# Routing weights evacuated through the scalar engine, second-half activation move shifted to the scalar engine, and weight staging overlaid on the FFN work buffers

A Trainium2 kernel in raw Bass, reviewed for correctness before it was run.

## The reference

~~~python
import numpy as np
import jax
import jax.numpy as jnp
def _softmax(x, axis=-1):
    return jax.nn.softmax(x, axis=axis)
def _gelu(x):
    return jax.nn.gelu(x, approximate=True)
def _silu(x):
    return jax.nn.silu(x)
def _sigmoid(x):
    return jax.nn.sigmoid(x)
def _layernorm(x, axis=-1, eps=1e-05):
    m = jnp.mean(x, axis=axis, keepdims=True)
    v = jnp.var(x, axis=axis, keepdims=True)
    return (x - m) / jnp.sqrt(v + eps)
def _scatter_add(tgt, idx, src, axis=0):
    return tgt.at[idx].add(src)
def _segment_sum(src, seg, n):
    return jax.ops.segment_sum(src, seg, n)
kernel_name = 'mk_sandwich_d1_jaxref_r8_f753cc'
def setup_inputs(seed: int=0):
    np.random.seed(seed)
    _w = jnp.asarray
    def _L0_attn_setup():
        import jax, jax.numpy as jnp
        import numpy as np
        B, T, IN_DIM, EMB = (8, 256, 128, 128)
        NEG_INF = -1e+30
        key = jax.random.key(seed)
        ks = jax.random.split(key, 7)
        s = 1.0 / np.sqrt(IN_DIM)
        return {'x': jax.random.normal(ks[0], (B, T, IN_DIM), dtype=jnp.float32), 'Wq': jax.random.normal(ks[1], (IN_DIM, EMB), dtype=jnp.float32) * s, 'bq': jax.random.normal(ks[2], (EMB,), dtype=jnp.float32) * 0.01, 'Wk': jax.random.normal(ks[3], (IN_DIM, EMB), dtype=jnp.float32) * s, 'bk': jax.random.normal(ks[4], (EMB,), dtype=jnp.float32) * 0.01, 'Wv': jax.random.normal(ks[5], (IN_DIM, EMB), dtype=jnp.float32) * s, 'bv': jax.random.normal(ks[6], (EMB,), dtype=jnp.float32) * 0.01}
    _L0_attn_in = _L0_attn_setup()
    def _L0_ffn_setup():
        import jax, jax.numpy as jnp
        import numpy as np
        HIDDEN = 128
        N_EXPERTS = 8
        TOP_K = 2
        INTER = 176
        N_SHARED = 2
        SCALE = 1.0
        key = jax.random.key(seed)
        ks = jax.random.split(key, 9)
        s_h = 1.0 / np.sqrt(HIDDEN)
        s_i = 1.0 / np.sqrt(INTER)
        x = jax.random.normal(ks[0], (2, 256, HIDDEN), dtype=jnp.float32)
        gate_w = jax.random.uniform(ks[1], (N_EXPERTS, HIDDEN), jnp.float32, -s_h, s_h)
        wg = jax.random.uniform(ks[2], (N_EXPERTS, HIDDEN, INTER), jnp.float32, -s_h, s_h)
        wu = jax.random.uniform(ks[3], (N_EXPERTS, HIDDEN, INTER), jnp.float32, -s_h, s_h)
        wd = jax.random.uniform(ks[4], (N_EXPERTS, INTER, HIDDEN), jnp.float32, -s_i, s_i)
        si = INTER * N_SHARED
        s_si = 1.0 / np.sqrt(si)
        swg = jax.random.uniform(ks[5], (HIDDEN, si), jnp.float32, -s_h, s_h)
        swu = jax.random.uniform(ks[6], (HIDDEN, si), jnp.float32, -s_h, s_h)
        swd = jax.random.uniform(ks[7], (si, HIDDEN), jnp.float32, -s_si, s_si)
        return {'x': x, 'gate_w': gate_w, 'wg': wg, 'wu': wu, 'wd': wd, 'swg': swg, 'swu': swu, 'swd': swd}
    _L0_ffn_in = _L0_ffn_setup()
    _d = {'L0_attn_x': _L0_attn_in['x'], 'L0_attn_Wq': _L0_attn_in['Wq'], 'L0_attn_bq': _L0_attn_in['bq'], 'L0_attn_Wk': _L0_attn_in['Wk'], 'L0_attn_bk': _L0_attn_in['bk'], 'L0_attn_Wv': _L0_attn_in['Wv'], 'L0_attn_bv': _L0_attn_in['bv'], 'L0_ffn_gate_w': _L0_ffn_in['gate_w'], 'L0_ffn_wg': _L0_ffn_in['wg'], 'L0_ffn_wu': _L0_ffn_in['wu'], 'L0_ffn_wd': _L0_ffn_in['wd'], 'L0_ffn_swg': _L0_ffn_in['swg'], 'L0_ffn_swu': _L0_ffn_in['swu'], 'L0_ffn_swd': _L0_ffn_in['swd']}
    _x0 = _d['L0_attn_x']
    _d['L0_attn_x'] = jax.random.normal(jax.random.fold_in(jax.random.key(seed), 1), (4, 1024, 128), dtype=_x0.dtype)
    del _x0
    return _d
def reference(L0_attn_x, L0_attn_Wq, L0_attn_bq, L0_attn_Wk, L0_attn_bk, L0_attn_Wv, L0_attn_bv, L0_ffn_gate_w, L0_ffn_wg, L0_ffn_wu, L0_ffn_wd, L0_ffn_swg, L0_ffn_swu, L0_ffn_swd):
    def _L0_attn_ref(x, Wq, bq, Wk, bk, Wv, bv):
        import jax, jax.numpy as jnp
        import numpy as np
        B, T, IN_DIM, EMB = (8, 256, 128, 128)
        NEG_INF = -1e+30
        q = x @ Wq + bq
        k = x @ Wk + bk
        v = x @ Wv + bv
        scale = jnp.asarray(EMB, x.dtype) ** 0.5
        scores = jnp.einsum('btd,bsd->bts', q, k) / scale
        Tq = scores.shape[-2]
        causal = jnp.tril(jnp.ones((Tq, Tq), dtype=bool))
        scores = jnp.where(causal, scores, jnp.asarray(NEG_INF, scores.dtype))
        m = jnp.max(scores, axis=(-2, -1), keepdims=True)
        e = jnp.exp(scores - m)
        w = e / jnp.sum(e, axis=(-2, -1), keepdims=True)
        return jnp.einsum('bts,bsd->btd', w, v)
    def _L0_ffn_ref(x, gate_w, wg, wu, wd, swg, swu, swd):
        import jax, jax.numpy as jnp
        import numpy as np
        HIDDEN = 128
        N_EXPERTS = 8
        TOP_K = 2
        INTER = 176
        N_SHARED = 2
        SCALE = 1.0
        B, S, H = x.shape
        xf = x.reshape(-1, H)
        T = xf.shape[0]
        logits = xf.astype(jnp.float32) @ gate_w.astype(jnp.float32).T
        scores = jax.nn.softmax(logits, axis=-1)
        topw, topi = jax.lax.top_k(scores, TOP_K)
        denom = topw.sum(axis=-1, keepdims=True) + 1e-20
        topw = topw / denom * SCALE
        wdense = jnp.zeros((T, N_EXPERTS), jnp.float32).at[jnp.arange(T)[:, None], topi].set(topw)
        hg = jnp.einsum('th,ehi->eti', xf, wg)
        hu = jnp.einsum('th,ehi->eti', xf, wu)
        eo = jnp.einsum('eti,eih->eth', jax.nn.silu(hg) * hu, wd)
        y = jnp.einsum('te,eth->th', wdense, eo)
        shared = jax.nn.silu(xf @ swg) * (xf @ swu) @ swd
        return (y + shared).reshape(B, S, H)
    x = L0_attn_x
    x = x + _layernorm(_L0_attn_ref(_layernorm(x, axis=-1), L0_attn_Wq, L0_attn_bq, L0_attn_Wk, L0_attn_bk, L0_attn_Wv, L0_attn_bv), axis=-1)
    x = x + _layernorm(_L0_ffn_ref(_layernorm(x, axis=-1), L0_ffn_gate_w, L0_ffn_wg, L0_ffn_wu, L0_ffn_wd, L0_ffn_swg, L0_ffn_swu, L0_ffn_swd), axis=-1)
    return x
_drawn_inputs = setup_inputs
def setup_inputs(seed=0):
    import zlib
    import numpy as np
    out = dict(_drawn_inputs(seed))
    spreads = {}
    factors = {'L0_attn_bq': 23.945, 'L0_attn_bk': 32.13, 'L0_attn_bv': 2.696}
    for name, (base, spread) in spreads.items():
        noise = np.random.default_rng([zlib.crc32(name.encode()), seed]).standard_normal(out[name].shape)
        drawn = base * np.exp(spread * noise) if base else spread * noise
        out[name] = jnp.asarray(drawn.astype(out[name].dtype))
    for name, factor in factors.items():
        out[name] = (out[name] * factor).astype(out[name].dtype)
    return out
~~~

## The kernel before

This version passed the check below.

Parts that the change does not touch are left out, as marked.

~~~python
from contextlib import ExitStack
import numpy as np
import concourse.bass as bass
from concourse import mybir
P = 128
NB, T, D = 4, 1024, 128
NT = T // P
HALF = 512
NH = T // HALF
TPH = HALF // P
NE, I, NS = 8, 176, 2
ROUTED, SHARED = NE * I, NS * I
FF = ROUTED + SHARED
NR = ROUTED // P
NC = -(-FF // P)
LASTC = FF - (NC - 1) * P
STEPS = NH * NC
ROUTED_STEPS = NH * NR
LAG_W, LAG_H, LAG_D = 1, 2, 4
SCORES_AT = 6
RING = 4
EPS = 1e-5
SCALE = float(D) ** -0.5
NEG = -1e30
UNITS = [(h, j) for h in range(NH) for j in range(TPH * (h + 1))]
NU = len(UNITS)
UNIT_COL = [max(0, P * j - HALF * h) for h, j in UNITS]
UNIT_AT = [sum(HALF - c for c in UNIT_COL[:u]) for u in range(NU)]
E_COLS = sum(HALF - c for c in UNIT_COL)
F32 = mybir.dt.float32
F32R = mybir.dt.float32r
BF16 = mybir.dt.bfloat16
ALU = mybir.AluOpType
ACT = mybir.ActivationFunctionType
AX = mybir.AxisListType
def rows(c):
    return LASTC if c == NC - 1 else P
def wb_count(k):
    return (k // NC) * NR + min(k % NC + 1, NR)
def sandwich(nc, x, Wq, bq, Wk, bk, Wv, bv, gate_w, wg, wu, wd, swg, swu, swd, out):
    ctx = ExitStack()
    with ctx:
        def sb(name, shape, dt=F32):
            return ctx.enter_context(nc.sbuf_tensor(name, shape, dt))
        def sem(name):
            return ctx.enter_context(nc.semaphore(name))
        ident = sb("ident", [P, P])
        identb = sb("identb", [P, P], BF16)
        ones = sb("ones", [P, P])
        maskb = sb("maskb", [P, P], BF16)
        before = sb("before", [P, NE, NE])
        neg_half = sb("neg_half", [P, NT])
        sel_two = sb("sel_two", [2 * NE, 2, ROUTED], BF16)
        sel = sb("sel", [2 * NE, ROUTED], F32R)
        Wqk_s = sb("Wqk_s", [P, 2, P])
        WqkT = sb("WqkT", [P, 2, P])
        Wv_s = sb("Wv_s", [P, P])
        bqk = sb("bqk", [P, 2])
        bq_rep = sb("bq_rep", [P, P])
        bv_b = sb("bv_b", [P, P])
        gw_s = sb("gw_s", [NE, P])
        A_h, A_l = sb("A_h", [P, P], F32R), sb("A_l", [P, P], F32R)
        wkbq_rep = sb("wkbq_rep", [P, P])
        wqbk = sb("wqbk", [P, 1])
        bqbk = sb("bqbk", [P, 1])
        gwT_s = sb("gwT_s", [P, NE])
        Wg_s, Wu_s, Wd_s = sb("Wg_s", [P, FF]), sb("Wu_s", [P, FF]), sb("Wd_s", [P, NC, P])
        Wg_h, Wg_l = sb("Wg_h", [P, FF], F32R), sb("Wg_l", [P, FF], F32R)
        Wu_h, Wu_l = sb("Wu_h", [P, FF], F32R), sb("Wu_l", [P, FF], F32R)
        Wd_h, Wd_l = sb("Wd_h", [P, NC, P], F32R), sb("Wd_l", [P, NC, P], F32R)
        X = sb("X", [P, NB, NT, P])
        Y = sb("Y", [P, NT, P])
        YT_h, YT_l = sb("YT_h", [P, T], F32R), sb("YT_l", [P, T], F32R)
        KK_h, KK_l = sb("KK_h", [P, T], F32R), sb("KK_l", [P, T], F32R)
        V = sb("V", [P, NT, P])
        VP = sb("VP", [P, NU, P])
        E = sb("E", [P, E_COLS])
        OT = sb("OT", [P, T])
        Y2_h, Y2_l = sb("Y2_h", [P, T], F32R), sb("Y2_l", [P, T], F32R)
        st = sb("st", [P, NT, 6])
        mu, dif, vs = sb("mu", [P, NT]), sb("dif", [P, NT]), sb("vs", [P, NT])
        ve = sb("ve", [P, NT])
# ... lines 83 to 94 left out
        ez = sb("ez", [P, 1])
        scratch = sb("scratch", [P, 1])
        gmax = sb("gmax", [P, NT])
        lg = sb("lg", [P, NT, NE])
        eg = sb("eg", [P, NT, NE])
        gsum = sb("gsum", [P, NT])
        grec = sb("grec", [P, NT])
        pg = sb("pg", [P, NT, NE])
        cmp_gt = sb("cmp_gt", [P, NT, NE, NE])
        cmp_eq = sb("cmp_eq", [P, NT, NE, NE])
        rank = sb("rank", [P, NT, NE])
        wsel = sb("wsel", [P, NT, NE])
        wn = sb("wn", [P, NT, NE])
        whl = sb("whl", [P, NT, 2, NE], F32R)
        wT = sb("wT", [2 * NE, T], F32R)
        S = sb("S", [P, 2, HALF])
        TU = sb("TU", [P, 2, HALF])
        H = sb("H", [P, RING, HALF])
        H_h, H_l = sb("H_h", [P, RING, HALF], F32R), sb("H_l", [P, RING, HALF], F32R)
        OF = sb("OF", [P, HALF])
        fst = sb("fst", [P, TPH, 6])
        fmu, fdif, fvs = sb("fmu", [P, TPH]), sb("fdif", [P, TPH]), sb("fvs", [P, TPH])
        fve = sb("fve", [P, TPH])
        frs = sb("frs", [P, TPH])
        FX = sb("FX", [P, TPH, P])
        def bank(name):
            return ctx.enter_context(nc.psum_tensor(name, [P, HALF], F32))
        SC = [bank("SC0"), bank("SC1")]
        GB, UB = [bank("GB0"), bank("GB1")], [bank("UB0"), bank("UB1")]
        WB, DB = bank("WB"), bank("DB")
        def score_banks(b):
            return 6 if isinstance(b, int) and b == 0 else 2
        def score_bank(b, u):
            return (SC + GB + UB)[u % score_banks(b)]
        x_loaded = sem("x_loaded")
        small_loaded = sem("small_loaded")
# ... lines 131 to 176 left out
        y2hi = sem("y2hi")
        y2lo = sem("y2lo")
        gate_ps = sem("gate_ps")
        lg_ready = sem("lg_ready")
        gexp = sem("gexp")
        whl_ready = sem("whl_ready")
        wT_ps = sem("wT_ps")
        wT_ready = sem("wT_ready")
        y2_moved = sem("y2_moved")
        gate_step = sem("gate_step")
        ties_ready = sem("ties_ready")
        prep_step = sem("prep_step")
        g_ps = sem("g_ps")
        u_ps = sem("u_ps")
        wb_ps = sem("wb_ps")
        d_ps = sem("d_ps")
        s_ready = sem("s_ready")
        u_used = sem("u_used")
        h_ready = sem("h_ready")
        hi_ready = sem("hi_ready")
        lo_ready = sem("lo_ready")
        fo_ev = sem("fo_ev")
        f_step = sem("f_step")
        fT_ps = sem("fT_ps")
        var4 = sem("var4")
        pow4 = sem("pow4")
        f_centred = sem("f_centred")
        c_products = sem("c_products")
        o_centred = sem("o_centred")
        out_ready = sem("out_ready")
        dve_step = sem("dve_step")
        def narrow(dst, ah, al, b):
            nc.tensor.matmul(dst, ah.bitcast(F32), b, start=True, stop=False)
            return nc.tensor.matmul(dst, al.bitcast(F32), b, start=False, stop=True)
        def split3(pe, out_ap, wh, wl, xh, xl):
            nc.tensor.matmul(out_ap, wh, xh, start=True, stop=False)
            nc.tensor.matmul(out_ap, wh, xl, start=False, stop=False)
            return nc.tensor.matmul(out_ap, wl, xh, start=False, stop=True)
        block = ctx.enter_context(nc.Block())
        @block.sync
        def _(sp):
# ... lines 218 to 226 left out
            sp.dma_start(bv_b[:, :], bv.rearrange("(o d) -> o d", o=1).to_broadcast([P, P])
                         ).then_inc(small_loaded, 16)
            rt = slice(0, ROUTED)
            sh = slice(ROUTED, FF)
            sp.dma_start(Wg_s[:, rt].rearrange("p (e i) -> p e i", e=NE),
                         wg.rearrange("e h i -> h e i")).then_inc(wg_loaded, 16)
            sp.dma_start(Wg_s[:, sh], swg).then_inc(wg_loaded, 16)
            sp.dma_start(Wu_s[:, rt].rearrange("p (e i) -> p e i", e=NE),
                         wu.rearrange("e h i -> h e i")).then_inc(wu_loaded, 16)
            sp.dma_start(Wu_s[:, sh], swu).then_inc(wu_loaded, 16)
            sp.dma_start(Wd_s[:, 0:NR, :], wd.rearrange("e i h -> (e i) h").rearrange("(c p) h -> p c h", p=P)
                         ).then_inc(wd_loaded, 16)
            full = NC - 1 - NR
            sp.dma_start(Wd_s[:, NR:NC - 1, :], swd[0:full * P, :].rearrange("(c p) h -> p c h", p=P)
                         ).then_inc(wd_loaded, 16)
            sp.dma_start(Wd_s[0:LASTC, NC - 1, :], swd[full * P:SHARED, :]).then_inc(wd_loaded, 16)
            for b in range(1, NB):
                sp.wait_ge(x_loaded, 16 * b)
# ... lines 245 to 251 left out
        def _(pool):
# ... lines 253 to 304 left out
            pool.wait_ge(wg_loaded, 32)
            split(Wg_h[:, :], Wg_l[:, :], Wg_s[:, :]).then_inc(wgu_split, 1)
            pool.wait_ge(wu_loaded, 32)
            split(Wu_h[:, :], Wu_l[:, :], Wu_s[:, :]).then_inc(wgu_split, 1)
            pow_attention(0, 0)
            pow_ln2(0, 0)
# ... lines 311 to 320 left out
            def lower(f, k, first):
                r = rows(k % NC)
                pool.wait_ge(h_ready, f * STEPS + k + 1)
                pool.wait_ge(hi_ready, f * STEPS + k + 1)
                if k >= RING or not first:
                    pool.wait_ge(d_ps, f * STEPS + k + 1 - RING)
                q = k % RING
                nc.gpsimd.tensor_tensor(H_l[0:r, q, :], H[0:r, q, :], H_h[0:r, q, :].bitcast(F32),
# ... lines 329 to 368 left out
        def _(pe):
# ... lines 370 to 392 left out
            def keys(b, h):
                c = slice(h * HALF, (h + 1) * HALF)
                pe.wait_ge(ylo, NH * b + h + 1)
                split3(pe, SC[h][:, :], A_h[:, :], A_l[:, :], YT_h[:, c], YT_l[:, c]).then_inc(kk_ps, 1)
            def values(b, h):
                pe.wait_ge(klo, NH * b + h + 1)
# ... lines 399 to 452 left out
            def y2T(b, h, alone=False):
                if h == 1 and not alone:
                    pe.wait_ge(f_centred, NH * (b - 1))
                pe.wait_ge(y2_ready, NH * b + h + 1)
                transposes(SC[h], lambda t: Y[:, h * TPH + t, :]).then_inc(y2T_ps, 1)
            def gate(b):
                pe.wait_ge(y2lo, NH * (b + 1))
                for t in range(NT):
                    yh, yl = (Y2_h, Y2_l) if t < TPH else (YT_h, YT_l)
                    c = slice(t * P, (t + 1) * P)
                    last = narrow(SC[0][:, NE * t:NE * (t + 1)], yh[:, c], yl[:, c], gwT_s[:, :])
                last.then_inc(gate_ps, 1)
            def weightsT(b, h, alone=False, last=False):
                if h == 0 and not alone:
                    pe.wait_ge(f_centred, NH * (b - 1) + 1)
                if h == 1 and not last:
                    pe.wait_ge(v_ev, NH * (b + 1) + 1)
                if h == 1 and last:
                    pe.wait_ge(klo, NH * (b + 1) + 1)
                pe.wait_ge(whl_ready, NH * b + h + 1)
# ... lines 473 to 477 left out
            def projections(f, k, first):
                g, c = divmod(k, NC)
                r = rows(c)
                ic = slice(c * P, c * P + r)
                tok = slice(g * HALF, (g + 1) * HALF)
                if k == 0:
                    pe.wait_ge(y2lo, NH * f + 1)
                if k == NC:
                    pe.wait_ge(y2_moved, f + 1)
                if k >= 2 or not first:
                    pe.wait_ge(s_ready, f * STEPS + k - 1)
                split3(pe, GB[k % 2][0:r, :], Wg_h[:, ic], Wg_l[:, ic], Y2_h[:, tok], Y2_l[:, tok]).then_inc(g_ps, 1)
                if k >= 2 and (k - 2) % NC < NR:
                    pe.wait_ge(u_used, f * ROUTED_STEPS + wb_count(k - 2))
                elif k >= 2 or not first:
                    pe.wait_ge(h_ready, f * STEPS + k - 1)
                split3(pe, UB[k % 2][0:r, :], Wu_h[:, ic], Wu_l[:, ic], Y2_h[:, tok], Y2_l[:, tok]).then_inc(u_ps, 1)
            def weights(f, k, first):
                g, c = divmod(k, NC)
                if c >= NR:
                    return
                if c == 0:
                    pe.wait_ge(wT_ready, NH * f + g + 1)
                if k > 0 or not first:
                    before_it = k if c else k - (NC - NR)
                    pe.wait_ge(h_ready, f * STEPS + before_it)
                nc.tensor.matmul(WB[:, :], sel[:, c * P:(c + 1) * P], wT[:, g * HALF:(g + 1) * HALF],
                                 start=True, stop=True).then_inc(wb_ps, 1)
            def down(f, k, first):
                c, r = k % NC, rows(k % NC)
                if c == 0 and (k > 0 or not first):
                    pe.wait_ge(fo_ev, NH * f + k // NC)
                pe.wait_ge(lo_ready, f * STEPS + k + 1)
                for i, (w, hh) in enumerate([(Wd_h, H_h), (Wd_h, H_l), (Wd_l, H_h)]):
                    last = nc.tensor.matmul(DB[:, :], w[0:r, c, :], hh[0:r, k % RING, :],
                                            start=c == 0 and i == 0, stop=c == NC - 1 and i == 2)
                last.then_inc(d_ps, 1)
            def fT(f, g, b=None):
                if b is not None and g == 1:
                    pe.wait_ge(o_centred, NH * b + 1)
                if b is not None and g == 0:
                    pe.wait_ge(y2lo, NH * (b + 1))
                if b is None and g == 1:
                    pe.wait_ge(wT_ready, NH * (f + 1) + 1 if f < NB - 1 else NH * NB)
                if b is None and g == 0:
                    pe.wait_ge(f_centred, NH * f)
                pe.wait_ge(fo_ev, NH * f + g + 1)
                transposes(SC[1], lambda t: OF[:, t * P:(t + 1) * P]).then_inc(fT_ps, 1)
            def body(b, first, last=False):
                f = b - 1
                for k in range(STEPS):
                    if last or k not in (SCORES_AT + 1, SCORES_AT + 2):
                        projections(f, k, first)
                        if k >= LAG_W:
                            weights(f, k - LAG_W, first)
                        if k >= LAG_D and (last or k != SCORES_AT + 3):
                            down(f, k - LAG_D, first)
                        elif k < LAG_D and not first:
                            down(f - 1, STEPS + k - LAG_D, False)
                    if k == 13 and not first:
                        fT(f - 1, 1, None if last else b)
                    if k == 20:
                        fT(f, 0, None if last else b)
                    if k == 3:
                        weightsT(f, 1, last=last)
# ... lines 543 to 550 left out
                    if k == 5:
                        values(b, 1)
                    if k == SCORES_AT:
                        scores(b, 0)
                        scores(b, 1)
                        projections(f, k + 1, first)
                        scores(b, 2)
                        weights(f, k, first)
                        scores(b, 3)
                        down(f, k + 1 - LAG_D, first)
# ... lines 561 to 563 left out
                        scores(b, 6)
                        weights(f, k + 1, first)
                        scores(b, 7)
                        down(f, k + 2 - LAG_D, first)
# ... lines 568 to 573 left out
                        max_all(b)
                    if k == SCORES_AT + 1:
                        sum_all(b)
                        attend(b, 0, 0, TPH)
                    if k == SCORES_AT + 2:
                        attend(b, 1, 0, 2)
                    if k == SCORES_AT + 3:
                        attend(b, 1, 2, TPH)
                    if k == SCORES_AT + 4:
                        attend(b, 1, TPH, NT)
                    if k == 11:
# ... lines 585 to 627 left out
            body(NB, False, last=True)
            for k in range(STEPS - LAG_D, STEPS):
                down(NB - 1, k, False)
            fT(NB - 1, 1)
        @block.scalar
        def _(act):
            act.wait_ge(small_loaded, 16 * 7)
            act.wait_ge(consts, 1)
            act.wait_ge(prep_ps, 1)
            nc.scalar.activation(bq_rep[:, :], ones[:, :], ACT.Copy, scale=bqk[:, 0:1])
            nc.scalar.activation(gwT_s[:, :], SC[0][:, 2 * P:2 * P + NE], ACT.Copy)
            nc.scalar.activation(WqkT[:, :, :], SC[0][:, 0:2 * P].rearrange("p (a n) -> p a n", a=2), ACT.Copy
                                 ).then_inc(prep_act, 1)
            def yT(b, h, alone=False):
                if h == 1 and not alone:
                    act.wait_ge(y2_moved, b)
                act.wait_ge(yT_ps, NH * b + h + 1)
                nc.scalar.activation(YT_h[:, h * HALF:(h + 1) * HALF], SC[h][:, :], ACT.Copy).then_inc(yhi, 1)
            def keys(b, h):
                act.wait_ge(kk_ps, NH * b + h + 1)
                nc.scalar.activation(KK_h[:, h * HALF:(h + 1) * HALF], SC[h][:, :], ACT.Identity,
                                     bias=wqbk[:, :]).then_inc(khi, 1)
            def exps(b, u):
                c0 = UNIT_COL[u]
                act.wait_ge(nb, NU * b + u + 1)
                nc.scalar.activation(E[:, UNIT_AT[u]:UNIT_AT[u] + HALF - c0], score_bank(b, u)[:, c0:HALF], ACT.Exp,
                                     bias=nbias[:, u:u + 1], accum_out=rsum[:, u:u + 1]
                                     ).then_inc(exps_done, 1)
            def factor(b):
                act.wait_ge(nmg_ready, b + 1)
                nc.scalar.activation(fac[:, :], val[:, :], ACT.Exp, bias=nmg[:, :]).then_inc(fexp, 1)
            def evacuate(b, h):
                act.wait_ge(pv_ps, NH * b + h + 1)
                nc.scalar.activation(OT[:, h * HALF:(h + 1) * HALF], SC[1 - h][:, :], ACT.Copy).then_inc(o_ev, 1)
            def y2T(b, h, alone=False):
                if h == 0 and not alone:
                    act.wait_ge(u_ps, (b - 1) * STEPS + NC)
                act.wait_ge(y2T_ps, NH * b + h + 1)
                dst = [Y2_h, YT_h][h]
                nc.scalar.activation(dst[:, h * HALF:(h + 1) * HALF], SC[h][:, :], ACT.Copy).then_inc(y2hi, 1)
            def gate(b):
                act.wait_ge(lg_ready, b + 1)
                nc.scalar.activation(eg[:, :, :], lg[:, :, :], ACT.Exp).then_inc(gexp, 1)
            def upper(f, k, first):
                r = rows(k % NC)
                act.wait_ge(h_ready, f * STEPS + k + 1)
                if k >= RING or not first:
                    act.wait_ge(d_ps, f * STEPS + k + 1 - RING)
                nc.scalar.activation(H_h[0:r, k % RING, :], H[0:r, k % RING, :], ACT.Copy).then_inc(hi_ready, 1)
            def silu(f, k, first):
                r = rows(k % NC)
                act.wait_ge(g_ps, f * STEPS + k + 1)
                if k >= 2 and (k - 2) % NC < NR:
                    act.wait_ge(u_used, f * ROUTED_STEPS + wb_count(k - 2))
                elif k >= 2 or not first:
                    act.wait_ge(h_ready, f * STEPS + k - 1)
                nc.scalar.activation(S[0:r, k % 2, :], GB[k % 2][0:r, :], ACT.Silu).then_inc(s_ready, 1)
            def ffn_evacuate(f, g):
                act.wait_ge(d_ps, f * STEPS + (g + 1) * NC)
                nc.scalar.activation(OF[:, :], DB[:, :], ACT.Copy).then_inc(fo_ev, 1)
            def body(b, first, last=False):
                f = b - 1
                for k in range(STEPS):
                    if k == 4 and not first:
                        ffn_evacuate(f - 1, 1)
                    if k == 18:
                        ffn_evacuate(f, 0)
                    silu(f, k, first)
                    if k >= LAG_H:
                        if last or k not in (SCORES_AT + 1, SCORES_AT + 2):
                            upper(f, k - LAG_H, first)
                    elif not first:
                        upper(f - 1, STEPS + k - LAG_H, False)
                    if last:
                        continue
                    if k == 1:
                        yT(b, 1)
                    if k == 3:
                        keys(b, 1)
                    if k == SCORES_AT:
                        for u in range(NU):
                            exps(b, u)
                            if u == 1:
                                upper(f, k + 1 - LAG_H, first)
                            if u == 5:
                                upper(f, k + 2 - LAG_H, first)
                        factor(b)
                    if k == 9:
                        evacuate(b, 0)
                    if k == 11:
                        evacuate(b, 1)
                    if k == 16:
                        y2T(b, 0)
                    if k == 18:
                        y2T(b, 1)
                    if k == 21:
                        gate(b)
                    if k == 24:
                        yT(b + 1, 0)
                    if k == 26:
                        keys(b + 1, 0)
            act.wait_ge(prep_dve, 1)
            yT(0, 0)
            yT(0, 1, alone=True)
# ... lines 732 to 743 left out
            body(1, True)
            with act.Fori(2, NB) as b:
                body(b, False)
            body(NB, False, last=True)
            for k in range(STEPS - LAG_H, STEPS):
                upper(NB - 1, k, False)
            ffn_evacuate(NB - 1, 1)
        @block.vector
        def _(dve):
            v = nc.vector
            LN_STEPS = 4
            DVE_STEPS = 3 * NH * LN_STEPS + 5
# ... lines 756 to 760 left out
            def begin(b):
                n[0], n[1] = b, -NH * LN_STEPS if isinstance(b, int) and b == 0 else 0
            m = [0]
            def prep(ins):
# ... lines 765 to 767 left out
            def merge(st, mu, dif, vs, ve, step):
                v.tensor_tensor(mu, st[:, :, 1], st[:, :, 4], ALU.add)
                v.tensor_tensor(dif, st[:, :, 1], st[:, :, 4], ALU.subtract)
                step(v.tensor_tensor(vs, st[:, :, 2], st[:, :, 5], ALU.add))
                v.tensor_scalar(mu, mu, 0.5, None, ALU.mult)
                step(v.scalar_tensor_tensor(dif, dif, 0.25, dif, ALU.mult, ALU.mult))
                step(v.scalar_tensor_tensor(ve, vs, 1.0 / D, dif, ALU.mult, ALU.add))
            def tiles(h):
                return slice(h * TPH, (h + 1) * TPH)
            def x_variance(slot, h, done):
                hs = tiles(h)
# ... lines 779 to 783 left out
            def normalise(slot, h):
                for i in range(h * TPH, (h + 1) * TPH):
                    last = v.tensor_scalar(Y[:, i, :], X[:, slot, i, :], mu[:, i:i + 1], rs[:, i:i + 1],
                                           ALU.subtract, ALU.mult)
                return last
            def ln1_variance(b, slot, loaded=16 * NB, alone=False):
                if not alone:
# ... lines 791 to 800 left out
            def yT(b, h):
                c = slice(h * HALF, (h + 1) * HALF)
                dve.wait_ge(yhi, NH * b + h + 1)
                v.tensor_tensor(YT_l[:, c], SC[h][:, :], YT_h[:, c].bitcast(F32), ALU.subtract).then_inc(ylo, 1)
            def keys(b, h):
                c = slice(h * HALF, (h + 1) * HALF)
# ... lines 807 to 813 left out
            def key_terms(b):
                dve.wait_ge(c_products, NH * (b + 1))
                step(v.tensor_reduce(cs[:, :], OT[:, :].rearrange("p (t d) -> p t d", d=P), AX.X, ALU.add))
                v.tensor_scalar(cs[:, :], cs[:, :], bqbk[:, :], SCALE, ALU.add, ALU.mult).then_inc(c_ev, 1)
            def shift(b, u):
                dve.wait_ge(sc_ps, NU * b + u + 1)
                v.tensor_reduce(nbias[:, u:u + 1], score_bank(b, u)[:, UNIT_COL[u]:HALF], AX.X, ALU.max, negate=True
                                ).then_inc(nb, 1)
            def maximum(b):
# ... lines 823 to 829 left out
                dve.wait_ge(maxB_ps, b + 1)
                v.tensor_scalar(nmg[:, :], SC[0][:, P:P + 1], -1.0, None, ALU.mult).then_inc(nmg_ready, 1)
            def sums(b):
                dve.wait_ge(fexp, b + 1)
# ... lines 834 to 836 left out
            def scale_values(b, h):
                u0, k = (0, TPH) if h == 0 else (TPH, NT)
                v.tensor_tensor(VP[:, u0:u0 + k, :], V[:, 0:k, :],
                                fac[:, u0:u0 + k, None].to_broadcast([P, k, P]), ALU.mult).then_inc(vp_ready, 1)
            def epsilon(b):
                dve.wait_ge(z_ps, b + 1)
                step(v.tensor_copy(zs[:, :], SC[0][:, P:P + 1]))
                v.tensor_scalar(ez[:, :], zs[:, :], zs[:, :], EPS, ALU.mult, ALU.mult).then_inc(ez_ready, 1)
            def o_variance(b, h):
                hs = tiles(h)
# ... lines 847 to 855 left out
            def x1(b, h):
                dve.wait_ge(pow2, NH * b + h + 1)
                dve.wait_ge(o_centred, NH * b + h + 1)
                for i in range(h * TPH, (h + 1) * TPH):
                    last = v.scalar_tensor_tensor(X[:, b, i, :], Y[:, i, :], rs[:, i:i + 1], X[:, b, i, :],
                                                  ALU.mult, ALU.add)
                last.then_inc(x1_ready, 1)
                dve.wait_ge(x1_ready, NH * b + h + 1)
# ... lines 864 to 868 left out
            def y2T(b, h):
                c = slice(h * HALF, (h + 1) * HALF)
                dve.wait_ge(y2hi, NH * b + h + 1)
                hi, lo = [(Y2_h, Y2_l), (YT_h, YT_l)][h]
                v.tensor_tensor(lo[:, c], SC[h][:, :], hi[:, c].bitcast(F32), ALU.subtract).then_inc(y2lo, 1)
            full = [P, NT, NE]
            cube = [P, NT, NE, NE]
# ... lines 876 to 881 left out
            GATE_STEPS = 12
            def gate_state(b, h):
                count = [0]
                half = slice(h * TPH, (h + 1) * TPH)
                full = [P, TPH, NE]
                cube = [P, TPH, NE, NE]
                def gstep(ins):
                    count[0] += 1
                    ins.then_inc(gate_step, 1)
                    dve.wait_ge(gate_step, (NH * b + h) * GATE_STEPS + count[0])
                return count, half, full, cube, gstep
            def rank_experts(b, h):
                count, half, full, cube, gstep = gate_state(b, h)
                dve.wait_ge(gexp, b + 1)
                gstep(v.tensor_reduce(gsum[:, half], eg[:, half, :], AX.X, ALU.add))
                gstep(v.reciprocal(grec[:, half], gsum[:, half]))
                gstep(v.tensor_tensor(pg[:, half, :], eg[:, half, :], grec[:, half, None].to_broadcast(full), ALU.mult))
                other = pg[:, half, None, :].to_broadcast(cube)
                own = pg[:, half, :, None].to_broadcast(cube)
                v.tensor_tensor(cmp_gt[:, half, :, :], other, own, ALU.is_gt)
                gstep(v.tensor_tensor(cmp_eq[:, half, :, :], other, own, ALU.is_equal))
                v.tensor_tensor(cmp_eq[:, half, :, :], cmp_eq[:, half, :, :],
                                before[:, None, :, :].to_broadcast(cube), ALU.mult).then_inc(ties_ready, 1)
            def choose_experts(b, h):
                count, half, full, cube, gstep = gate_state(b, h)
# ... lines 907 to 910 left out
                gstep(v.scalar_tensor_tensor(wsel[:, half, :], rank[:, half, :], 2.0, pg[:, half, :],
                                             ALU.is_lt, ALU.mult))
                gstep(v.tensor_reduce(gsum[:, half], wsel[:, half, :], AX.X, ALU.add))
                gstep(v.tensor_scalar(gsum[:, half], gsum[:, half], 1e-20, None, ALU.add))
                gstep(v.reciprocal(grec[:, half], gsum[:, half]))
                gstep(v.tensor_tensor(wn[:, half, :], wsel[:, half, :], grec[:, half, None].to_broadcast(full), ALU.mult))
                gstep(v.tensor_copy(whl[:, half, 0, :], wn[:, half, :]))
                assert count[0] == GATE_STEPS
                v.tensor_tensor(whl[:, half, 1, :], wn[:, half, :], whl[:, half, 0, :].bitcast(F32), ALU.subtract
                                ).then_inc(whl_ready, 1)
            def weightsT(b, h, alone=False):
                if h == 0 and not alone:
                    dve.wait_ge(wb_ps, (b - 1) * ROUTED_STEPS + NR)
                if h == 1 and not alone:
                    dve.wait_ge(wb_ps, b * ROUTED_STEPS)
                dve.wait_ge(wT_ps, NH * b + h + 1)
                v.tensor_copy(wT[:, h * HALF:(h + 1) * HALF], SC[1 - h][0:2 * NE, :]).then_inc(wT_ready, 1)
            def move_second_half(f, first):
                c = slice(HALF, T)
                if not first:
                    dve.wait_ge(u_ps, f * STEPS)
                v.tensor_copy(Y2_h[:, c], YT_h[:, c].bitcast(F32))
                v.tensor_copy(Y2_l[:, c], YT_l[:, c].bitcast(F32)).then_inc(y2_moved, 1)
            def product(f, k, first):
                c, r = k % NC, rows(k % NC)
                dve.wait_ge(s_ready, f * STEPS + k + 1)
                dve.wait_ge(u_ps, f * STEPS + k + 1)
                if c < NR:
                    if c >= 2:
                        dve.wait_ge(h_ready, f * STEPS + k - 1)
                    v.tensor_tensor(TU[0:r, k % 2, :], S[0:r, k % 2, :], UB[k % 2][0:r, :], ALU.mult
                                    ).then_inc(u_used, 1)
                else:
                    if k >= RING or not first:
                        dve.wait_ge(lo_ready, f * STEPS + k + 1 - RING)
                    v.tensor_tensor(H[0:r, k % RING, :], S[0:r, k % 2, :], UB[k % 2][0:r, :], ALU.mult
                                    ).then_inc(h_ready, 1)
            def weigh(f, k, first):
                dve.wait_ge(u_used, f * ROUTED_STEPS + wb_count(k))
                dve.wait_ge(wb_ps, f * ROUTED_STEPS + wb_count(k))
                if k >= RING or not first:
                    dve.wait_ge(lo_ready, f * STEPS + k + 1 - RING)
                v.tensor_tensor(H[:, k % RING, :], TU[:, k % 2, :], WB[:, :], ALU.mult).then_inc(h_ready, 1)
            F_STEPS = 4 * NH
            def ffn_ln(f, g):
                count = [0]
                def fstep(ins):
                    count[0] += 1
                    ins.then_inc(f_step, 1)
                    dve.wait_ge(f_step, f * F_STEPS + g * 4 + count[0])
                dve.wait_ge(fT_ps, NH * f + g + 1)
                for t in range(TPH):
                    last = v.bn_stats(fst[:, t, :], SC[1][:, t * P:(t + 1) * P])
                fstep(last)
                merge(fst, fmu[:, :], fdif[:, :], fvs[:, :], fve[:, :], fstep)
                v.tensor_scalar(fve[:, :], fve[:, :], EPS, None, ALU.add).then_inc(var4, 1)
                v.tensor_tensor(FX[:, :, :], SC[1][:, :].rearrange("p (t d) -> p t d", d=P),
                                fmu[:, :, None].to_broadcast([P, TPH, P]), ALU.subtract).then_inc(f_centred, 1)
            def ffn_out(f, g):
                dve.wait_ge(pow4, NH * f + g + 1)
                dve.wait_ge(f_centred, NH * f + g + 1)
                for t in range(TPH):
                    xo = X[:, f, g * TPH + t, :]
                    last = v.scalar_tensor_tensor(xo, FX[:, t, :], frs[:, t:t + 1], xo, ALU.mult, ALU.add)
                last.then_inc(out_ready, 1)
            def body(b, first, last=False):
                slot = (b + 1) % NB
                f = b - 1
                for k in range(STEPS):
                    if k % NC < NR:
                        product(f, k, first)
                    if 0 < k % NC <= NR and (last or k != SCORES_AT + 1):
                        weigh(f, k - LAG_W, first)
                    if k % NC >= NR:
                        product(f, k, first)
                    if k == 0:
                        move_second_half(f, first)
                        rank_experts(f, 1)
                    if k == 1:
                        choose_experts(f, 1)
                    if k == 4:
                        weightsT(f, 1, first)
                    if k == 15 and not first:
                        ffn_ln(f - 1, 1)
                    if k == 17 and not first:
                        ffn_out(f - 1, 1)
                    if k == 21:
                        ffn_ln(f, 0)
                    if k == 22:
                        ffn_out(f, 0)
                    if last:
                        continue
# ... lines 1003 to 1009 left out
                    if k == 4:
                        keys(b, 1)
                    if k == SCORES_AT:
                        values(b, 1)
                        for u in range(NU):
# ... lines 1015 to 1019 left out
                        scale_values(b, 0)
                    if k == SCORES_AT + 1:
                        epsilon(b)
                        scale_values(b, 1)
# ... lines 1024 to 1059 left out
            dve.wait_ge(prep_ps, 2)
            prep(v.tensor_scalar(A_h[:, :], SC[1][:, 0:P], SCALE, None, ALU.mult))
            v.scalar_tensor_tensor(A_l[:, :], SC[1][:, 0:P], SCALE, A_h[:, :].bitcast(F32), ALU.mult, ALU.subtract)
            v.tensor_scalar(wqbk[:, :], SC[1][:, P:P + 1], SCALE, None, ALU.mult)
# ... lines 1064 to 1102 left out
_INS = ["L0_attn_x", "L0_attn_Wq", "L0_attn_bq", "L0_attn_Wk", "L0_attn_bk", "L0_attn_Wv", "L0_attn_bv",
        "L0_ffn_gate_w", "L0_ffn_wg", "L0_ffn_wu", "L0_ffn_wd", "L0_ffn_swg", "L0_ffn_swu", "L0_ffn_swd"]
def kernel(**inputs):
# ... lines 1106 to 1109 left out
    for name in _INS:
        a = np.ascontiguousarray(inputs[name])
        arrays[f"in_{name}"] = a
        args.append(nc.dram_tensor(f"in_{name}", a.shape, mybir.dt.from_np(a.dtype), kind="ExternalInput").ap())
    args.append(nc.dram_tensor("out_0", (NB, T, D), F32, kind="ExternalOutput").ap())
# ... lines 1115 to 1118 left out
~~~

## The change

The change takes work off the vector engine in the FFN. The scalar engine now copies each broadcast routing-weight bank `WB` into a two-slot SBUF buffer `WS`, so `weigh` reads only SBUF and the PE can refill `WB` as soon as the copy is done. The scalar engine also takes over `move_second_half`. The staging areas `Wg_s` and `Wu_s`, dead once they are split, share one tensor `work` with `S`, `TU` and `H` to make room.

~~~diff
--- before.py
+++ after.py
@@ -36,8 +36,10 @@
 def rows(c):
     return LASTC if c == NC - 1 else P
 def wb_count(k):
     return (k // NC) * NR + min(k % NC + 1, NR)
+def routed_step(i):
+    return (i // NR) * NC + i % NR
 def sandwich(nc, x, Wq, bq, Wk, bk, Wv, bv, gate_w, wg, wu, wd, swg, swu, swd, out):
     ctx = ExitStack()
     with ctx:
         def sb(name, shape, dt=F32):
@@ -63,9 +65,9 @@
         wkbq_rep = sb("wkbq_rep", [P, P])
         wqbk = sb("wqbk", [P, 1])
         bqbk = sb("bqbk", [P, 1])
         gwT_s = sb("gwT_s", [P, NE])
-        Wg_s, Wu_s, Wd_s = sb("Wg_s", [P, FF]), sb("Wu_s", [P, FF]), sb("Wd_s", [P, NC, P])
+        Wd_s = sb("Wd_s", [P, NC, P])
         Wg_h, Wg_l = sb("Wg_h", [P, FF], F32R), sb("Wg_l", [P, FF], F32R)
         Wu_h, Wu_l = sb("Wu_h", [P, FF], F32R), sb("Wu_l", [P, FF], F32R)
         Wd_h, Wd_l = sb("Wd_h", [P, NC, P], F32R), sb("Wd_l", [P, NC, P], F32R)
         X = sb("X", [P, NB, NT, P])
@@ -106,11 +108,15 @@
         wsel = sb("wsel", [P, NT, NE])
         wn = sb("wn", [P, NT, NE])
         whl = sb("whl", [P, NT, 2, NE], F32R)
         wT = sb("wT", [2 * NE, T], F32R)
-        S = sb("S", [P, 2, HALF])
-        TU = sb("TU", [P, 2, HALF])
-        H = sb("H", [P, RING, HALF])
+        work = sb("work", [P, (2 + 2 + RING) * HALF])
+        ring = work[:, :].rearrange("p (n t) -> p n t", t=HALF)
+        S = ring[:, 0:2, :]
+        TU = ring[:, 2:4, :]
+        H = ring[:, 4:4 + RING, :]
+        WS = sb("WS", [P, 2, HALF])
+        Wg_s, Wu_s = work[:, 0:FF], work[:, FF:2 * FF]
         H_h, H_l = sb("H_h", [P, RING, HALF], F32R), sb("H_l", [P, RING, HALF], F32R)
         OF = sb("OF", [P, HALF])
         fst = sb("fst", [P, TPH, 6])
         fmu, fdif, fvs = sb("fmu", [P, TPH]), sb("fdif", [P, TPH]), sb("fvs", [P, TPH])
@@ -188,8 +194,9 @@
         prep_step = sem("prep_step")
         g_ps = sem("g_ps")
         u_ps = sem("u_ps")
         wb_ps = sem("wb_ps")
+        ws_ready = sem("ws_ready")
         d_ps = sem("d_ps")
         s_ready = sem("s_ready")
         u_used = sem("u_used")
         h_ready = sem("h_ready")
@@ -498,10 +505,9 @@
                     return
                 if c == 0:
                     pe.wait_ge(wT_ready, NH * f + g + 1)
                 if k > 0 or not first:
-                    before_it = k if c else k - (NC - NR)
-                    pe.wait_ge(h_ready, f * STEPS + before_it)
+                    pe.wait_ge(ws_ready, f * ROUTED_STEPS + wb_count(k) - 1)
                 nc.tensor.matmul(WB[:, :], sel[:, c * P:(c + 1) * P], wT[:, g * HALF:(g + 1) * HALF],
                                  start=True, stop=True).then_inc(wb_ps, 1)
             def down(f, k, first):
                 c, r = k % NC, rows(k % NC)
@@ -646,8 +652,15 @@
             def keys(b, h):
                 act.wait_ge(kk_ps, NH * b + h + 1)
                 nc.scalar.activation(KK_h[:, h * HALF:(h + 1) * HALF], SC[h][:, :], ACT.Identity,
                                      bias=wqbk[:, :]).then_inc(khi, 1)
+            def move_second_half(f, first):
+                c = slice(HALF, T)
+                if not first:
+                    act.wait_ge(u_ps, f * STEPS)
+                act.wait_ge(y2lo, NH * (f + 1))
+                nc.scalar.activation(Y2_h[:, c], YT_h[:, c].bitcast(F32), ACT.Copy)
+                nc.scalar.activation(Y2_l[:, c], YT_l[:, c].bitcast(F32), ACT.Copy).then_inc(y2_moved, 1)
             def exps(b, u):
                 c0 = UNIT_COL[u]
                 act.wait_ge(nb, NU * b + u + 1)
                 nc.scalar.activation(E[:, UNIT_AT[u]:UNIT_AT[u] + HALF - c0], score_bank(b, u)[:, c0:HALF], ACT.Exp,
@@ -673,8 +686,14 @@
                 act.wait_ge(h_ready, f * STEPS + k + 1)
                 if k >= RING or not first:
                     act.wait_ge(d_ps, f * STEPS + k + 1 - RING)
                 nc.scalar.activation(H_h[0:r, k % RING, :], H[0:r, k % RING, :], ACT.Copy).then_inc(hi_ready, 1)
+            def weights(f, k, first):
+                i = wb_count(k) - 1
+                act.wait_ge(wb_ps, f * ROUTED_STEPS + i + 1)
+                if i >= 2 or not first:
+                    act.wait_ge(h_ready, f * STEPS + routed_step(i - 2) + 1)
+                nc.scalar.activation(WS[:, i % 2, :], WB[:, :], ACT.Copy).then_inc(ws_ready, 1)
             def silu(f, k, first):
                 r = rows(k % NC)
                 act.wait_ge(g_ps, f * STEPS + k + 1)
                 if k >= 2 and (k - 2) % NC < NR:
@@ -692,13 +711,17 @@
                         ffn_evacuate(f - 1, 1)
                     if k == 18:
                         ffn_evacuate(f, 0)
                     silu(f, k, first)
+                    if 0 < k % NC <= NR and (last or k not in (SCORES_AT + 1, SCORES_AT + 2)):
+                        weights(f, k - LAG_W, first)
                     if k >= LAG_H:
                         if last or k not in (SCORES_AT + 1, SCORES_AT + 2):
                             upper(f, k - LAG_H, first)
                     elif not first:
                         upper(f - 1, STEPS + k - LAG_H, False)
+                    if k == 0:
+                        move_second_half(f, first)
                     if last:
                         continue
                     if k == 1:
                         yT(b, 1)
@@ -708,10 +731,14 @@
                         for u in range(NU):
                             exps(b, u)
                             if u == 1:
                                 upper(f, k + 1 - LAG_H, first)
+                            if u == 2:
+                                weights(f, k, first)
                             if u == 5:
                                 upper(f, k + 2 - LAG_H, first)
+                            if u == 6:
+                                weights(f, k + 1, first)
                         factor(b)
                     if k == 9:
                         evacuate(b, 0)
                     if k == 11:
@@ -924,14 +951,8 @@
                 if h == 1 and not alone:
                     dve.wait_ge(wb_ps, b * ROUTED_STEPS)
                 dve.wait_ge(wT_ps, NH * b + h + 1)
                 v.tensor_copy(wT[:, h * HALF:(h + 1) * HALF], SC[1 - h][0:2 * NE, :]).then_inc(wT_ready, 1)
-            def move_second_half(f, first):
-                c = slice(HALF, T)
-                if not first:
-                    dve.wait_ge(u_ps, f * STEPS)
-                v.tensor_copy(Y2_h[:, c], YT_h[:, c].bitcast(F32))
-                v.tensor_copy(Y2_l[:, c], YT_l[:, c].bitcast(F32)).then_inc(y2_moved, 1)
             def product(f, k, first):
                 c, r = k % NC, rows(k % NC)
                 dve.wait_ge(s_ready, f * STEPS + k + 1)
                 dve.wait_ge(u_ps, f * STEPS + k + 1)
@@ -946,12 +967,13 @@
                     v.tensor_tensor(H[0:r, k % RING, :], S[0:r, k % 2, :], UB[k % 2][0:r, :], ALU.mult
                                     ).then_inc(h_ready, 1)
             def weigh(f, k, first):
                 dve.wait_ge(u_used, f * ROUTED_STEPS + wb_count(k))
-                dve.wait_ge(wb_ps, f * ROUTED_STEPS + wb_count(k))
+                dve.wait_ge(ws_ready, f * ROUTED_STEPS + wb_count(k))
                 if k >= RING or not first:
                     dve.wait_ge(lo_ready, f * STEPS + k + 1 - RING)
-                v.tensor_tensor(H[:, k % RING, :], TU[:, k % 2, :], WB[:, :], ALU.mult).then_inc(h_ready, 1)
+                v.tensor_tensor(H[:, k % RING, :], TU[:, k % 2, :], WS[:, (wb_count(k) - 1) % 2, :],
+                                ALU.mult).then_inc(h_ready, 1)
             F_STEPS = 4 * NH
             def ffn_ln(f, g):
                 count = [0]
                 def fstep(ins):
@@ -983,9 +1005,8 @@
                         weigh(f, k - LAG_W, first)
                     if k % NC >= NR:
                         product(f, k, first)
                     if k == 0:
-                        move_second_half(f, first)
                         rank_experts(f, 1)
                     if k == 1:
                         choose_experts(f, 1)
                     if k == 4:
~~~

## The check

The check is the build for the chip, then a run in the instruction-level simulator with its race detector on. The run must end, and the outputs must be finite and agree with the reference within bounds. The ways it can end:

A. it passes
B. a data race: two accesses to the same memory (SBUF, PSUM or DRAM) that nothing orders, a PSUM bank conflict among them
C. a semaphore race: a wait that different increments can meet, or an increment or clear that is not ordered with a wait and can change what the wait sees
D. deadlock or hang: instructions wait on each other for ever, whether the build finds the cycle, the simulator stops, or the run times out
E. NaN or inf turns up in an output or on the way
F. wrong values: finite, but they differ from the reference by more than the check allows
G. a read of memory that was never written or still holds another tile's data, or an access out of bounds
H. the build refuses the kernel: no space, an operand or instruction that the hardware rules do not allow, or a check of the builder such as low-precision accumulation
I. the chip stops the program with an error

## The review, before the run

Constants: NR = 11, NC = 14, STEPS = 28, ROUTED_STEPS = 22, FF = 1760, RING = 4.

**Overlay.** `work` has 8·512 = 4096 columns. `Wg_s` is 0:1760 and `Wu_s` is 1760:3520, so both fit. They overlap all of `S` and `TU`, `H` slots 0 and 1, and most of slot 2.
- Pool is the only visible reader of the staging, and it signals `wgu_split`.
- The first `S` write waits for `g_ps`. The first `TU` and `H` writes wait for `u_ps`. Both follow PE matmuls that read the split weights.
- The PE's wait on `wgu_split` is in an omitted part, but the earlier version needed it too.
- SBUF use falls by 14080 bytes and rises by 4096 per partition. The slices and rearranges are ordinary.

**WB.** The PE writes it and only the scalar engine reads it. The PE waits `ws_ready >= f*22 + wb_count(k) - 1`, so every earlier copy is finished. At k = 0 of a later f this is f·22, the full previous total. DVE's lost direct `wb_ps` wait is kept transitively through `ws_ready`.

**Count of `ws_ready`.** `0 < k % NC <= NR` gives steps 1–11 and 15–25, which is 22 calls. In a non-last body, steps 7 and 8 are skipped and `weights(f, 6)` and `weights(f, 7)` run inside the exponent loop. The order stays 5, 6, 7, 8. The last body skips nothing.

**WS slots.** Slot i%2 is reused after `weigh` of i-2.
- For i = 0 in a later f, `routed_step(-2)` = -14+9 = -5, so the wait is f·28-4. That is step 23 of the previous f, routed index 20, slot 0.
- i = 1 gives f·28-3, which is step 24.
- i = 13 gives step 14.
- `weigh` reads `(wb_count(k) - 1) % 2`, the same index. `h_ready` rises in step order, because at k = 11 `weigh(10)` precedes `product(11)`.

**Moved copy.** `y2lo >= NH*(f+1)` covers DVE's write of `YT_l`. Through `y2hi` it also covers the scalar engine's own `YT_h` write.
- `u_ps >= f*STEPS` covers the PE's reads of the old second half.
- `yT(b, 1)` still waits `y2_moved >= b`, now signalled one step earlier in its own stream.
- DVE's next `YT_l` write follows `yhi`, hence follows the move.
- The data are already F32R values, so copying them again is exact.

**Circular waits in ordinary steps.** Scalar step k runs `silu(k)`, `weights(k-1)`, `upper(k-2)`. The PE issues `projections(k)` then `weights(k-1)`, and the latter needs only scalar `weights(k-2)`. DVE `weigh(k-1)` comes next to `product(k)`, which needed `silu(k)` anyway. At k = 11 and 25, `weigh` comes first, but nothing sits between it and that product.

**Score section, the least trusted place.** Scalar order is exps 0, 1, `upper(5)`, exps 2, `weights(6)`, exps 3–5, `upper(6)`, exps 6, `weights(7)`.
- PE `weights(6)` follows `scores(2)`, whose bank is freed by exps 0. PE `weights(7)` follows `scores(6)`, freed by exps 4. Both are available in time.
- `upper(6)` needs `weigh(6)`, which needs `weights(6)`, already earlier in the scalar stream.
- DVE's `weigh(6)` is in an omitted part of its shift loop. It must come after `shift(2)`, since exps 2 needs it. The old PE order made its data available only after `scores(2)`, so a later placement is natural. An earlier one would deadlock.

**Lost ordering.** PE `weights` no longer waits for `h_ready` of the previous step, so the PE knows about one DVE step less. The visible reuses of `SC`, `UB` and `DB` have waits of their own (among them `f_centred`, `o_centred`, `y2lo`, `klo`, `u_used`, `fo_ev`). An omitted reuse that leaned on the old wait would be a race.

**Numerics.** The fp32 copy of `WB` does not change the product.

Chances: A 0.74, B 0.10, C 0.02, D 0.08, E 0.01, F 0.02, G 0.01, H 0.01, I 0.01.

Forecast: A

## The result

The version passed the check.

## Which parts matter

Each of these was run through the same check:

- the change without its part at lines 928 to 987 (from `def move_second_half(f, first):`) of the kernel before: failed with a data race ("RaceCondition: Single-core race (core 0) / WRITE(Y2_h) without proper synchronization with prior op WRITE(Y2_h) which is Activation instruction #29, but this WRITE is only synchronized with Activation instructions through #28. / Prior Instruction I-2577 : ACT Activation wait:S[y2lo]>=2 out=[dt.float32r@Y2_h_set+512:[[1024, 128], [1, 512]]] in=[dt.float32@YT_h_set+512:[[1024, 128], [1, 512]], 0, 1, 0] func=ActivationFunctionType.Copy ")

## Why

The version passed with the race detector on. The printed lines account for most of that, and one run with a part left out tests one of the places directly.

**One mover for the second half.** `move_second_half` now stands on the scalar engine only, and the vector engine's definition and call are gone. The run that kept the old vector part (lines 928 to 987) failed on two writes of `Y2_h`. The prior one was an Activation carrying `wait:S[y2lo]>=2`. Since the wait is `NH * (f + 1)` and NH is 2, that is f = 0. The later write was "only synchronized with Activation instructions through #28", while the prior write was #29. Deleting the old mover is therefore part of the change's correctness.

That part also holds the `weigh` edit, and the run stopped at `Y2_h`. It says nothing about `weigh` left reading `WB`.

**Inputs of the moved copy.** `act.wait_ge(y2lo, NH * (f + 1))` orders the vector engine's write of `YT_l` before the read. It also covers the scalar engine's own `YT_h` write, because the vector `y2T` waits for `y2hi`. For f >= 1 the printed lines also order the `YT_l` read by a longer path: the PE's `fT(f - 1, 0, f)` waits for the same `y2lo` count before the `projections` whose `g_ps` the scalar engine's `silu` needs. No run left this line out. `act.wait_ge(u_ps, f * STEPS)` keeps the copy behind the PE's last reads of the old half. `yT(b, 1)` waits `y2_moved >= b` before it overwrites `YT_h`.

**The `WB` bank.** The PE writes it and the scalar engine reads it. `act.wait_ge(wb_ps, f * ROUTED_STEPS + i + 1)` orders write before read. `pe.wait_ge(ws_ready, f * ROUTED_STEPS + wb_count(k) - 1)` orders read before the next write. At k = 14, `wb_count` is 12, so the PE waits for 11 copies, all of the first half. Each f makes 22 copies, at steps 1 to 11 and 15 to 25, or inside the exponent loop for 6 and 7.

**The `WS` slots.** Writer and reader both index by routed count: `i % 2` and `(wb_count(k) - 1) % 2`. At k = 14 the index `wb_count(k) - 1` is 11, so the slot is 1, while `k % 2` is 0. A reader using `k % 2`, as `TU` does, would take the wrong slot throughout the second half (not run).

Reuse waits for `routed_step(i - 2) + 1`. At i = 0 of a later f, `routed_step(-2)` is -5, so the wait is f·28 - 4. That is the end of step 23 of the previous f, which is routed index 20 in slot 0.

**Order inside the score section.** On the scalar engine `weights(f, k, first)` stands at u == 2 and `upper(f, k + 2 - LAG_H, first)` at u == 5. With k = 6 these are step 6's copy, then step 6's `upper`. That `upper` waits for step 6's `h_ready`, which `weigh` gives only after step 6's `ws_ready`. Swapped, the scalar engine would wait on a result that needs its own later copy, a deadlock (not run).

**The overlay.** `Wg_s` takes columns 0 to 1760 of `work` and `Wu_s` 1760 to 3520, under `S`, `TU` and `H` slots 0 to 2. `S` is written after `g_ps`, and `TU` and `H` after `u_ps`. These follow matmuls that read the split weights.

**Not settled.** The PE's wait on `wgu_split` and the place of the vector engine's step-6 `weigh` are in lines left out. The pass shows that they work without showing how. No run isolates the overlay, the `WS` parity or the score-section order.

## On a chip

The pass says nothing about time: the Trainium skill's page "ScalarE: Activation LUTs" gives about 186 ns + 0.833 ns per element for an ACTIVATE with immediate scale and bias, so each 512-column copy of `WB` should cost the scalar engine roughly 0.6 µs, 22 times per f. Whether the vector engine's relief outweighs that is not shown by any run.

## The review in hindsight

The forecast was right. The deciding steps were the count of 22 `ws_ready` increments, the slot check with `routed_step(-2)`, and the reading of `y2lo` as cover for both `YT_h` and `YT_l`.

One statement is too mild: "so the PE knows about one DVE step less". In an ordinary routed stretch, the old wait before the `WB` matmul of step k proved `h_ready` through step k-1. The new `ws_ready` wait leads back through the scalar copy of step k-1 to `h_ready` of step k-3. The `u_used` wait in the preceding `projections` proves product k-1, which follows only `weigh(k-3)`. Two steps are lost. The review did list this as a remaining risk, and the pass closes it.

It also never said that the vector engine's copy had to disappear, though the run with that part kept failed exactly there.

## What to carry to other kernels

When a copy moves from one engine to another, check that the old one is gone as well as that the new one has its waits. With both left in, this kernel raced on the destination. The new engine must also be ordered after data that the old engine produced itself, as the wait on `y2lo` does here.
